# A change to a kernel

A Trainium2 kernel in raw Bass. Each change is traced through the code before it is run; then its result is given, and at the end why.

## The inputs

From the reference program:

~~~python
kernel_name = 'mk_macaron_d1_jaxref_r8_9a9d88'
~~~

The reference program's inputs, by name, type and shape:

~~~text
L0_attn_X: float32 [16, 256, 256]
L0_attn_Wq: float32 [256, 512]
L0_attn_Wk: float32 [256, 256]
L0_attn_Wv: float32 [256, 256]
L0_attn_Wo: float32 [512, 256]
L0_ffn_w_norm: float32 [256]
L0_ffn_w_router: float32 [256, 32]
L0_ffn_w_gate: float32 [32, 256, 176]
L0_ffn_w_up: float32 [32, 256, 176]
L0_ffn_w_down: float32 [32, 176, 256]
L0_ffn_sw_gate: float32 [256, 704]
L0_ffn_sw_up: float32 [256, 704]
L0_ffn_sw_down: float32 [704, 256]
L0_ffn_w_shared_gate: float32 [256, 1]
~~~

## The kernel

This version passes the check below. Parts that the changes do not touch are left out, as marked.

~~~python
from contextlib import ExitStack
import numpy as np
import concourse.bass as bass
from concourse import mybir
P = 128
F32 = mybir.dt.float32
F32R = mybir.dt.float32r
BF16 = mybir.dt.bfloat16
I32 = mybir.dt.int32
U32 = mybir.dt.uint32
ALU = mybir.AluOpType
ACT = mybir.ActivationFunctionType
AX = mybir.AxisListType
SEQS, SEQ, C = 16, 256, 256
T = SEQS * SEQ
KC = C // P
HEADS, KV_HEADS, HD = 16, 8, 32
REP = HEADS // KV_HEADS
E, TOPK, FE = 32, 4, 176
FS = 704
CAP = 128
LN_EPS, RMS_EPS = 1e-5, 1e-6
BLK = 512
NB = T // BLK
TJ = BLK // P
MT = 6
LAST = FS - 5 * P
GU = 2 * MT - 1
RW = E + 2
PAD = P
# ... lines 31 to 37 left out
HELD_X = 4
ZW = C + E
HELD_F = 3
TILES = T // P
# ... lines 42 to 44 left out
class Stage:
    def __init__(self, signals):
        self.signals = signals
# ... lines 48 to 54 left out
def split_matmul(nc, out, w_hi, w_lo, x_hi, x_lo, first, last):
    nc.tensor.matmul(out, w_hi, x_hi, start=first, stop=False)
    nc.tensor.matmul(out, w_lo, x_hi, start=False, stop=False)
    return nc.tensor.matmul(out, w_hi, x_lo, start=False, stop=last)
class SharedWeights:
    def __init__(self, nc, m, ins, sb, sem):
        self.ins, self.m, self.nc = ins, m, nc
# ... lines 62 to 105 stand in the diff
        dve.wait_ge(self.down_hi_made, 1)
        for hi, lo, raw in self.down_splits:
            dve.tensor_tensor(lo, raw, hi.bitcast(F32), ALU.subtract).then_inc(self.lo_made, 1)
        dve.tensor_copy(self.m.down_lo[LAST:P, MT - 1, :], self.m.zeros[LAST:P, 0:C]).then_inc(self.lo_made, 1)
class AttentionWeights:
    def __init__(self, nc, m, ins, sb, sem):
        self.ins, self.m = ins, m
# ... lines 113 to 115 left out
        self.loaded = sem("attention_loaded")
        self.hi_made = sem("attention_hi_made")
        self.splits = []
    def list_splits(self):
        m = self.m
        for k in range(KC):
            for group in range(2):
                for r in range(REP):
                    q = self.q[:, k, :].rearrange("p (g j r d) -> p g r j d", g=2, r=REP, d=HD)[:, group, r]
                    n = REP * group + r
                    hi = m.qk_hi[:, k, n, :].rearrange("p (j d) -> p j d", d=HD)
                    lo = m.qk_lo[:, k, n, :].rearrange("p (j d) -> p j d", d=HD)
# ... lines 128 to 131 left out
    def load_tables(self, sp):
        self.n_loads = 2 + 4 * 4 + 3
        for dst, src in ((self.m.cos[:], self.ins["cos"]), (self.m.sin[:], self.ins["sin"])):
            sp.dma_start(dst, src).then_inc(self.loaded, 16)
    def load_projections(self, sp):
        for dst, name in ((self.q, "Wq"), (self.k, "Wk"), (self.v, "Wv")):
            sp.dma_start(dst[:], self.ins[name].rearrange("(k p) n -> p k n", p=P)).then_inc(self.loaded, 16)
        wo = self.ins["Wo"].rearrange("(g j r d) n -> g r j d n", g=2, r=REP, d=HD)
        for group in range(2):
            for r in range(REP):
                for j in range(4):
                    sp.dma_start(self.m.o[j * HD:(j + 1) * HD, REP * group + r, :], wo[group, r, j]
                                 ).then_inc(self.loaded, 16)
    def high_part(self, act, n):
        if n == 0:
            act.wait_ge(self.loaded, 16 * self.n_loads)
        hi, lo, raw = self.splits[n]
        act.copy(hi, raw).then_inc(self.hi_made, 1)
    def low_part(self, dve, n):
        hi, lo, raw = self.splits[n]
        dve.wait_ge(self.hi_made, n + 1)
        dve.tensor_tensor(lo, raw, hi.bitcast(F32), ALU.subtract)
class Front:
    def __init__(self, nc, m, src, sb, sem):
        self.m, self.src = m, src
# ... lines 157 to 162 left out
        self.half = sb("half", [P, HELD_F, TJ], F32)
# ... lines 164 to 176 left out
    def load(self, sp, b):
        q = b % HELD_F
        sp.dma_start(self.blocks[q], self.src[bass.ds(b * BLK, BLK), :].rearrange("(j p) c -> p j c", p=P)
                     ).then_inc(self.x_loaded[q], 16)
    def step(self, dve, ins, apart=False):
# ... lines 182 to 191 left out
    def statistics(self, dve, b):
        for j in range(TJ):
            ins = self.read(dve, b, j)
        self.variances(dve, b, ins)
    def variances(self, dve, b, ins):
        q = b % HELD_F
        self.step(dve, ins, apart=True)
# ... lines 199 to 202 left out
        self.step(dve, dve.tensor_scalar(var_in[:, q, 0, :], var, LN_EPS, None, ALU.add))
        self.step(dve, dve.reciprocal(var_in[:, q, 1, :], var_in[:, q, 0, :]))
        self.step(dve, dve.tensor_tensor(var_in[:, q, 1, :], var_in[:, q, 1, :], var, ALU.mult))
        dve.tensor_scalar(var_in[:, q, 1, :], var_in[:, q, 1, :], RMS_EPS, None, ALU.add).then_inc(self.vars_ready, 1)
    def scales(self, pool, b):
        q = b % HELD_F
        pool.wait_ge(self.vars_ready, b + 1)
        pool.tensor_tensor(self.rstd[:, q], self.var_in[:, q], self.m.neg_half[:], ALU.pow).then_inc(self.rstd_ready, 1)
        pool.tensor_scalar(self.back[:, q], self.moments[:, q, :, 0], -1.0, None, ALU.mult)
        pool.wait_ge(self.rstd_ready, b + 1)
        pool.tensor_tensor(self.z_scale[:, q], self.rstd[:, q, 0], self.rstd[:, q, 1], ALU.mult)
        pool.tensor_scalar(self.half[:, q], self.rstd[:, q, 0], 0.5, None, ALU.mult).then_inc(self.factors_ready, 1)
        pool.wait_ge(self.factors_ready, b + 1)
# ... lines 216 to 297 stand in the diff
        def sb(name, shape, dt, scope=ctx):
            return scope.enter_context(nc.sbuf_tensor(f"{name}_{tag}", shape, dt))
        def psum(name, shape):
            return ctx.enter_context(nc.psum_tensor(f"{name}_{tag}", shape, F32))
        signals = []
        begun = {}
        def sem(name, total=0):
            if name not in m.shared:
                m.shared[name] = (nc.alloc_semaphore(name=name), total)
                signals.append(m.shared[name][0])
                begun[signals[-1]] = 0
            else:
                begun[m.shared[name][0]] = m.shared[name][1]
            return m.shared[name][0]
        def reached(engine, signal, value):
            engine.wait_ge(signal, begun.get(signal, 0) + value)
# ... lines 314 to 318 left out
        LEAD = 18
# ... lines 320 to 328 left out
        gathered_rows = sb("rows", [P, HELD_ROWS, ZW], F32)
# ... lines 330 to 335 left out
        weights, attention_weights = None, None
        with ExitStack() as until_routed:
# ... lines 338 to 342 left out
            if attention_next:
                weights = SharedWeights(nc, m, ins, lambda name, shape, dt: sb(name, shape, dt, until_routed), sem)
# ... lines 345 to 357 left out
        base = sb("base", [P, HELD_X, TJ, C], F32)
# ... lines 359 to 378 left out
        silu = sb("silu", [P, 2, BLK], F32)
        act_gu = sb("act_gu", [P, 2, BLK], F32)
        a_hi = sb("a_hi", [P, MT, BLK], F32R)
# ... lines 382 to 389 stand in the diff
        base = [base[:, n] for n in range(HELD_X)] + [base_fourth[:]]
        back = [x[:, 0], x[:, 1], spare[:, 0], spare[:, 1]]
        zT = [psum(f"zT{k}", [P, BLK]) for k in range(KC)]
        small = psum("small", [P, BLK])
        logits = small[:, 0:TJ * RW].rearrange("p (j e) -> p j e", e=RW)
        upto = small[:, 256:256 + P]
# ... lines 396 to 426 left out
        gu_ready = sem("gu_ready", GU * NB)
        silu_ready = sem("silu_ready", MT * NB)
        prod_ready = sem("prod_ready", MT * NB)
        a_hi_ready = sem("a_hi_ready", MT * NB)
        a_lo_ready = sem("a_lo_ready", MT * NB)
# ... lines 432 to 465 left out
        def pieces_beside(e):
            first = LEAD + 2 * e + e // 2
# ... lines 468 to 488 left out
        def make_z(r, pieces=range(TJ)):
# ... lines 490 to 493 left out
            for j in pieces:
                nc.scalar.activation(z[:, q, j, :], front.blocks[h][:, j, :], ACT.Identity,
                                     bias=front.z_shift[:, h, j:j + 1],
                                     scale=front.z_scale[:, h, j:j + 1]).then_inc(z_ready, 1)
        def x_hi_parts(r):
# ... lines 499 to 501 left out
            for k in range(KC):
                reached(act, zT_ready, r * KC + k + 1)
                nc.scalar.activation(x_hi[h][:, k, :], zT[k][:], ACT.Copy, scale=m.w_norm[:, k:k + 1]).then_inc(hi_ready, 1)
        def x_lo_parts(r):
            for k in range(KC):
                reached(dve, hi_ready, r * KC + k + 1)
                dve.scalar_tensor_tensor(out=x_lo[held(r)][:, k, :], in0=zT[k][:], scalar=m.w_norm[:, k:k + 1],
                                         in1=x_hi[held(r)][:, k, :].bitcast(F32), op0=ALU.mult,
                                         op1=ALU.subtract).then_inc(lo_ready, 1)
        def input_split(pe):
            reached(pe, lo_ready, KC)
        def on_sync(sp, before, following):
# ... lines 514 to 521 left out
            def store_z(r):
                reached(sp, z_ready, TJ * (r + 1))
                sp.dma_start(block_rows(m.z_rows, r)[:, :, 0:C], z[:, r % 2]).then_inc(z_stored[r % 2], 16)
            def store_probs(r):
                reached(sp, probs_ready, r + 1)
                sp.dma_start(block_rows(m.z_rows, r)[:, :, C:ZW], probs[:, r % 2]).then_inc(probs_stored[r % 2], 16)
            def store_base(r):
                reached(sp, base_ready, TJ * (r + 1))
                sp.dma_start(block_rows(acc, r), base[held(r)]).then_inc(base_stored, 16)
            def store_out(b):
# ... lines 532 to 535 left out
                sp.dma_start(block_rows(acc, b), base[held(b)]).then_inc(out_stored[held(b)], 16)
# ... lines 537 to 550 left out
            def load_gate_up(e):
                for half, name in enumerate(("w_gate", "w_up")):
                    sp.dma_start(w_gu[:, e % HELD_W, half, :, :], ins[name][e].rearrange("(p k) f -> p k f", k=KC)
                                 ).then_inc(w_gu_loaded[e % HELD_W], 16)
            def load_down(e):
                sp.dma_start(w_down[:, e % HELD_W, :, :], ins["w_down"][e].rearrange("(p k) n -> p k n", k=2)
                             ).then_inc(w_down_loaded[e % HELD_W], 16)
            def slot(b, f, r, s):
# ... lines 559 to 568 left out
                store_counts(r)
                if r == NB - 1:
                    load_ranks()
                if s is not None and s + 1 < NB:
# ... lines 573 to 579 stand in the diff
            if before:
                before.wait_stored(sp)
            if attention_weights:
                attention_weights.load_tables(sp)
# ... lines 584 to 590 left out
            for e in range(HELD_W):
                load_gate_up(e)
                load_down(e)
            for e in range(HELD_W, E):
# ... lines 595 to 597 left out
                load_down(e)
# ... lines 599 to 617 left out
        def on_gpsimd(pool, before, following):
            def make_base(r):
                q = r % HELD_F
                reached(pool, front.scales_ready, r + 1)
                if MERGED <= r < NB - 1:
                    reached(pool, out_stored[held(r)], 16)
                for j in range(TJ):
                    pool.tensor_scalar(base[held(r)][:, j, :], front.blocks[q][:, j, :], front.base_scale[:, q, j:j + 1],
                                       front.base_shift[:, q, j:j + 1], ALU.mult, ALU.add).then_inc(base_ready, 1)
            def gather(e):
# ... lines 628 to 630 left out
                pool.indirect_dma_start(
                    out=gathered_rows[:, n, :], out_offset=None, in_=m.z_rows,
                    in_offset=bass.IndirectOffsetOnAxis(ap=slots[:, e:e + 1], axis=0),
                    bounds_check=last_row, oob_is_err=False).then_inc(gathered[n], 16)
            def add(e):
                at_least(pool, added, 16 * e)
                reached(pool, y_scaled, e + 1)
                pool.indirect_dma_start(
                    out=acc, out_offset=bass.IndirectOffsetOnAxis(ap=slots[:, e:e + 1], axis=0),
# ... lines 640 to 645 stand in the diff
                make_base(0)
                make_base(1)
                make_base(2)
            else:
                make_base(0)
                front.scales(pool, 1)
                make_base(1)
                weights.high_down(pool)
                front.scales(pool, 2)
                make_base(2)
            for r in range(3, NB - 2):
                front.scales(pool, r)
                make_base(r)
            for r in range(NB - 2, NB):
                front.scales(pool, r)
            for r in range(NB - 2, NB):
                make_base(r)
            for q in range(2):
                reached(pool, z_stored[q], 16 * (NB // 2))
# ... lines 665 to 670 stand in the diff
            for e in range(E):
                add(e)
                if e + HELD_ROWS < E:
                    gather(e + HELD_ROWS)
        def on_tensor(pe, before, following):
            def turn_logits(r):
                reached(pe, lT_taken, r + 1)
                at_least(pe, counted, r)
                for j in range(TJ):
                    last = nc.tensor.transpose(logits[:, j, :], logitsT[0:RW, j * P:(j + 1) * P], m.ident[0:RW, 0:RW])
                last.then_inc(logits_ready, 1)
            def count(r):
                reached(pe, chosen_ready, r + 1)
                for j in range(TJ):
                    at = slice(j * E, (j + 1) * E)
                    for k in range(TOPK):
                        last = nc.tensor.matmul(upto[at, :], chosen[:, j * TOPK + k, :], m.upto[:], start=k == 0,
                                                stop=k == TOPK - 1)
                last.then_inc(pos_ready, 1)
            def tile_starts():
                reached(pe, counted, NB)
                reached(pe, rank_loaded, 16 * 4)
                nc.tensor.matmul(starts, m.earlier[:], rank[:, :, P - 1], start=True, stop=True).then_inc(starts_ready, 1)
            def find(r):
                reached(pe, in_tile_ready, 1)
                at_least(pe, lists_ready, r if r > 4 else r - 1)
                for n in range(4):
                    g, e = divmod(r * 4 + n, E8)
                    at = slice(g * TILES, (g + 1) * TILES)
                    last = nc.tensor.matmul(listed(r)[:, n, :], in_tile[at, e, :], rank[at, e, :], start=True, stop=True)
                last.then_inc(listed_ready, 1)
# ... lines 702 to 708 stand in the diff
                    elif (c - behind) % 2 == 0:
                        reached(pe, silu_ready, b * MT + (c - behind) // 2 + 1)
                    else:
                        reached(pe, prod_ready, b * MT + (c - behind) // 2 + 1)
                last = split_matmul(nc, gu_bank(b, c)[:], m.gu_hi[:, k, c, :], m.gu_lo[:, k, c, :],
# ... lines 714 to 716 left out
            def down_proj(b, j, mts):
                bank = down_bank(b, j)
                if mts[0] == 0:
# ... lines 720 to 725 left out
                    if weights and b == 0 and j == 0:
                        reached(pe, weights.lo_made, weights.total)
                at = slice(j * P, (j + 1) * P)
# ... lines 729 to 831 left out
            def turn_products(e):
                reached(pe, prod_done, e + 1)
                reached(pe, xT_copied, min(e + 2, E))
                for k in range(2):
                    last = nc.tensor.transpose(prodT_ps[:, k, :], prod[:, e % 2, k:FE:2], m.ident[:])
# ... lines 837 to 844 left out
                for k in range(2):
                    last = nc.tensor.matmul(y_ps, prodT[:, e % 2, k, :], w_down[:, n, k, :], start=k == 0, stop=k == 1)
                last.then_inc(y_ready, 1)
# ... lines 848 to 854 stand in the diff
                slot(b, *ROUTES[b])
            lead()
            turn_rows(0)
# ... lines 858 to 873 left out
        def on_scalar(act, before, following):
            def take_logits(r):
                reached(act, lT_ready, r + 1)
                at_least(act, logits_ready, r)
                nc.scalar.copy(logitsT[0:RW, :], zT[0][0:RW, :]).then_inc(lT_taken, 1)
            def exponentials(r):
# ... lines 880 to 884 left out
                nc.scalar.activation(warm[:], m.w_norm[:, 0:1], ACT.Silu).then_inc(warmed, 1)
            def silu_of(b, mt):
# ... lines 887 to 891 left out
                else:
                    nc.scalar.activation(silu[LAST:P, mt % 2, :], bank[0:LAST, :], ACT.Silu).then_inc(silu_ready, 1)
            def a_hi_part(b, mt):
# ... lines 895 to 897 left out
                nc.scalar.copy(a_hi[rows_, mt, :], act_gu[rows_, mt % 2, :]).then_inc(a_hi_ready, 1)
# ... lines 899 to 949 left out
            def followup(p):
                if p < LAST_PIECE:
                    b, i = piece_of(p)
                    if i < GU * HALVES and i % 4 == 1:
# ... lines 954 to 965 left out
                at_least(act, added, 16 * (e - HELD_Y + 1))
                nc.scalar.activation(y[:, e % HELD_Y, :], y_ps, ACT.Copy,
                                     scale=gathered_rows[:, e % HELD_ROWS, C + e:C + e + 1]).then_inc(y_scaled, 1)
# ... lines 969 to 978 stand in the diff
            for b in range(1, MERGED):
                slot(b, *ROUTES[b])
            for p in range(0, LEAD):
# ... lines 982 to 994 left out
        def on_vector(dve, before, following):
            def step(ins_, apart=False):
                front.step(dve, ins_, apart)
            def statistics(r):
                if r < NB:
                    front.statistics(dve, r)
# ... lines 1001 to 1031 left out
            def take_counts(r):
                reached(dve, pos_ready, r + 1)
                at_least(dve, counts_stored[r % 2], 16 * (r // 2))
                dve.tensor_copy(counts[:, r % 2, :], upto).then_inc(counted, 1)
# ... lines 1036 to 1046 left out
            def list_tiles():
# ... lines 1048 to 1050 left out
                dve.tensor_copy(rank[:, :, P - 1], m.tile_f[:].to_broadcast([P, E8])).then_inc(in_tile_ready, 1)
            def list_experts(r):
# ... lines 1053 to 1062 left out
                dve.scalar_tensor_tensor(out=slots[:, r * 4:(r + 1) * 4], in0=token[:, s], scalar=-float(P),
                                         in1=local[:, s], op0=ALU.add, op1=ALU.add).then_inc(lists_ready, 1)
# ... lines 1065 to 1075 left out
            def a_lo_part(b, mt):
                reached(dve, a_hi_ready, b * MT + mt + 1)
                if mt < MT - 1:
                    dve.tensor_tensor(a_lo[:, mt, :], act_gu[:, mt % 2, :], a_hi[:, mt, :].bitcast(F32),
                                      ALU.subtract).then_inc(a_lo_ready, 1)
                else:
                    dve.tensor_tensor(a_hi[LAST:P, mt, :], act_gu[0:LAST, mt % 2, :], a_hi[0:LAST, mt, :].bitcast(F32),
                                      ALU.subtract).then_inc(a_lo_ready, 1)
            def outputs(b, half):
# ... lines 1085 to 1092 left out
                for j in (2 * half, 2 * half + 1):
                    if b < MERGED or b == NB - 1:
                        under = base[h] if b < MERGED else back[b - MERGED]
                        dve.scalar_tensor_tensor(out=base[h][:, j, :], in0=down_bank(b, j), scalar=half_gate[:, b, j:j + 1],
                                                 in1=under[:, j, :], op0=ALU.mult, op1=ALU.add).then_inc(out_ready, 1)
# ... lines 1098 to 1100 left out
            def combine(b):
                reached(dve, reloaded[b - MERGED], 16)
                dve.tensor_tensor(base[held(b)], base[held(b)], back[b - MERGED], ALU.add).then_inc(combined, 1)
# ... lines 1104 to 1182 left out
            def followup(p):
# ... lines 1184 to 1188 left out
                if 1 <= p <= LAST_PIECE:
# ... lines 1190 to 1197 left out
                    for half in range(2):
                        if i == ends[half]:
                            outputs(b, half)
            def copy_rows(e):
                reached(dve, xT_ready, e + 1)
                at_least(dve, gu_done, e - 1)
                for k in range(KC):
                    last = dve.tensor_scalar(xT[:, e % 2, k, :], xT_ps[:, k, :], m.w_norm_pairs[:, k:k + 1], None,
# ... lines 1206 to 1212 left out
                reached(dve, prodT_ready, e + 1)
                at_least(dve, y_ready, e - 1)
                dve.tensor_copy(prodT[:, e % 2], prodT_ps).then_inc(prodT_copied, 1)
# ... lines 1216 to 1225 stand in the diff
            lead()
            copy_rows(0)
            for e in range(E):
                if e + 1 < E:
                    copy_rows(e + 1)
                first, *middle, last_piece = pieces_beside(e)
                followup(first)
# ... lines 1233 to 1253 left out
        stage.on_sync, stage.on_gpsimd, stage.on_tensor = on_sync, on_gpsimd, on_tensor
        stage.on_scalar, stage.on_vector = on_scalar, on_vector
        stage.two_banks_taken, stage.all_banks_taken = two_banks_taken, all_banks_taken
        stage.turn, stage.make_z, stage.x_hi_parts, stage.x_lo_parts = turn, make_z, x_hi_parts, x_lo_parts
        stage.front, stage.input_split = front, input_split
        return stage
def attention(nc, m, src, dst, before):
    ctx = ExitStack()
    with ctx:
        def sb(name, shape, dt):
            return ctx.enter_context(nc.sbuf_tensor(f"{name}_at", shape, dt))
        def psum(name, shape):
            return ctx.enter_context(nc.psum_tensor(f"{name}_at", shape, F32))
        signals = []
        def sem(name):
            signals.append(nc.alloc_semaphore(name=f"{name}_at"))
            return signals[-1]
        QT = SEQ // P
# ... lines 1272 to 1274 left out
        JH = 4
# ... lines 1276 to 1350 left out
        sp, pe, act, pool, dve = nc.sync, nc.tensor, nc.scalar, nc.gpsimd, nc.vector
        def load_norm(sp, b):
            q = b % HELD
            at_least(sp, stored[q], 16 * (b // HELD))
            sp.dma_start(xn[:, q], seq_rows(src, b)).then_inc(xn_loaded[q], 16)
# ... lines 1356 to 1366 left out
        def project(b, q, n, halves=(0, 1)):
# ... lines 1368 to 1373 left out
            for c in halves:
                for k in range(KC):
# ... lines 1376 to 1379 left out
                    else:
                        at = slice(c * P, (c + 1) * P)
# ... lines 1382 to 1412 left out
        def denominators(b, g):
            pe.wait_ge(summed, b * GROUPS + g + 1)
            at_least(pe, den_taken, b * GROUPS + g)
            for of_both in (False, True):
                for j in range(JH):
                    if of_both:
                        weights = both[:, g, j]
                    else:
                        weights = probs[:, QT * g, j].rearrange("p (r s) -> p r s", r=REP)[:, :, 0:P]
                    at = slice(of_both * P, (of_both + 1) * P)
# ... lines 1423 to 1425 left out
        def output(b):
# ... lines 1427 to 1429 left out
            for t in range(QT):
                for g in range(GROUPS):
                    if t == 0 and g == 1:
                        pe.wait_ge(y_lo_ready, b * GROUPS + GROUPS)
                    for r in range(REP):
                        at = slice(r * SEQ + t * P, r * SEQ + (t + 1) * P)
# ... lines 1436 to 1439 left out
        def tensor_slot(b, q, behind=True, ahead=True, further=True, following=None):
# ... lines 1441 to 1478 left out
        def aT_hi_part(b):
            act.wait_ge(aT_ready, b + 1)
            at_least(act, piece_ready, 4 * b)
            nc.scalar.copy(aT_hi[:], pj[0][:]).then_inc(aT_hi_ready, 1)
        def copy_v(b, q):
            act.wait_ge(piece_ready, 4 * b + 4)
            at_least(act, pv_done, UNITS * (b - 1))
            nc.scalar.copy(v[:, q], pj[PIECE_BANK[3]][:]).then_inc(v_copied, 1)
# ... lines 1487 to 1498 left out
        def take_values(b, g, engine=act, copy=nc.scalar.copy):
# ... lines 1500 to 1503 left out
            copy(pv_sb[:, g, :], pv[:]).then_inc(taken, 1)
        def y_hi_part(b, g, engine=act, copy=nc.scalar.copy):
            engine.wait_ge(y_ready, b * GROUPS + g + 1)
            at_least(engine, out_ready, b)
            copy(y_hi[:, g, :], y[:, g, :]).then_inc(y_hi_ready, 1)
        def scalar_slot(b, q, held, behind=True, ahead=True, further=True, following=None):
# ... lines 1510 to 1535 left out
        def root(b):
            pool.wait_ge(var_ready, b + 1)
            at_least(pool, a_ready, b)
            pool.tensor_tensor(rstd[:], var_in[:], m.neg_half[:, 0, 0:QT], ALU.pow).then_inc(rstd_ready, 1)
# ... lines 1540 to 1547 left out
        def rope_sum(b, q, n):
            c = 2 * ((n - 1) % PIECES)
            pool.wait_ge(sin_done, b * PIECES + n + 1)
            pool.tensor_tensor(roped[:, q, c:c + 2, :], by_cos[:, n], by_sin[:, n], ALU.add).then_inc(roped_ready, 1)
        def causal(b, u):
# ... lines 1553 to 1555 left out
            pool.affine_select(out=diag, in_=diag, compare_op=ALU.is_ge, fill=m.zero_reg, base=0,
                               pattern=[[0, JH], [0, REP], [1, P]], channel_multiplier=-1).then_inc(probs_ready, 1)
# ... lines 1558 to 1585 left out
        def statistics(b):
            q = b % HELD
            at_least(dve, shift_ready, b)
            dve.wait_ge(xn_loaded[q], 16 * (b // HELD + 1))
            for t in range(QT):
                ins = dve.bn_stats(stats[:, t, :], xn[:, q, t, :])
            ins.then_inc(stat, 1)
            wait_apart(dve, stat, b * 2 + 1, marks)
            for t in range(QT):
                ins = dve.bn_aggr(moments[:, t, :], stats[:, t, :])
            ins.then_inc(stat, 1)
            dve.wait_ge(stat, b * 2 + 2)
            dve.tensor_scalar(var_in[:], moments[:, :, 1], LN_EPS, None, ALU.add).then_inc(var_ready, 1)
# ... lines 1599 to 1608 left out
        def add_tiles(b, g):
# ... lines 1610 to 1613 left out
            first = probs[:, QT * g].rearrange("p j (r s) -> p j r s", r=REP)[:, :, :, P:SEQ]
# ... lines 1615 to 1635 left out
        def vector_slot(b, following=None):
            behind, further = b > 0, b + 2 < SEQS
# ... lines 1638 to 1754 left out
        def on_sync(sp, before, following):
            for b in range(SEQS):
                if b == SEQS - 4:
                    sp.wait_ge(o_lo_ready, 1)
                    for n in range(4):
                        sp.wait_ge(stored[n], 16)
                    for n in range(4, HELD):
                        sp.wait_ge(stored[n], 32)
                    for n in range(HELD_F):
                        following.front.load(sp, n)
                store(b)
                if b + HELD < SEQS:
                    load_norm(sp, b + HELD)
        def on_tensor(pe, before, following):
            before.two_banks_taken(pe)
            tensor_slot(0, 0, behind=False)
            with pe.Fori(0, SEQS // 2 - 2) as i:
                for q in range(2):
                    tensor_slot(i * 2 + (q + 1), 1 - q)
            tensor_slot(SEQS - 3, 1)
            tensor_slot(SEQS - 2, 0, further=False)
            tensor_slot(SEQS - 1, 1, ahead=False, further=False, following=following)
        def on_scalar(act, before, following):
            scalar_slot(0, 0, 2, behind=False)
            nc.scalar.copy(o_hi[:], m.o[:]).then_inc(o_hi_ready, 1)
            with act.Fori(0, (SEQS - 4) // HELD) as i:
                for n in range(1, HELD + 1):
                    scalar_slot(i * HELD + n, n % 2, (n + 2) % HELD)
            scalar_slot(SEQS - 3, 1, (SEQS - 1) % HELD)
            scalar_slot(SEQS - 2, 0, 0, further=False, following=following)
            scalar_slot(SEQS - 1, 1, 0, ahead=False, further=False, following=following)
        def on_gpsimd(pool, before, following):
            m.zero_reg = pool.to_reg(0.0)
            root(0)
            root(1)
            for n in range(PIECES):
                rope_sin(0, n)
                rope_sum(0, 0, n)
            gpsimd_slot(0, 0)
            with pool.Fori(0, SEQS // 2 - 2) as i:
                for q in range(2):
                    gpsimd_slot(i * 2 + (q + 1), 1 - q)
            gpsimd_slot(SEQS - 3, 1)
            gpsimd_slot(SEQS - 2, 0, further=False, following=following)
            gpsimd_last_slot(following)
        def on_vector(dve, before, following):
            vector_slot(0)
            dve.wait_ge(o_hi_ready, 1)
            dve.tensor_tensor(o_lo[:], m.o[:], o_hi[:].bitcast(F32), ALU.subtract).then_inc(o_lo_ready, 1)
            for b in range(1, SEQS - 3):
                vector_slot(b)
            for b in range(SEQS - 3, SEQS - 1):
                vector_slot(b, following)
            vector_last_slot(following)
# ... lines 1809 to 1817 left out
        stage.on_sync, stage.on_gpsimd, stage.on_tensor = on_sync, on_gpsimd, on_tensor
        stage.on_scalar, stage.on_vector = on_scalar, on_vector
        return stage
def build(nc, ins, out):
    m = Memory()
    ctx = ExitStack()
    with ctx:
        def sb(name, shape, dt):
            return ctx.enter_context(nc.sbuf_tensor(name, shape, dt))
        m.gu_hi = sb("gu_hi", [P, KC, GU, P], F32R)
        m.gu_lo = sb("gu_lo", [P, KC, GU, P], F32R)
        m.down_hi = sb("down_hi", [P, MT, C], F32R)
        m.down_lo = sb("down_lo", [P, MT, C], F32R)
        m.router_hi = sb("router_hi", [P, KC, P], F32R)
        m.router_lo = sb("router_lo", [P, KC, P], F32R)
# ... lines 1833 to 1837 left out
        m.w_norm = sb("w_norm", [P, KC], F32)
        m.w_norm_pairs = sb("w_norm_pairs", [P, KC], F32)
        m.zeros = sb("zeros", [P, ZW], F32)
        m.cos = sb("cos", [P, SEQ], F32)
        m.sin = sb("sin", [P, SEQ], F32)
        m.ident = sb("ident", [P, P], F32)
        m.upto = sb("upto", [P, P], BF16)
        m.earlier = sb("earlier", [P, P], BF16)
        m.slot_f = sb("slot_f", [P, P], F32)
        m.part_f = sb("part_f", [P, 1], F32)
        m.pad_f = sb("pad_f", [P, 1], F32)
        m.tile_f = sb("tile_f", [P, 1], F32)
        m.ones_f = sb("ones_f", [P, HD], F32)
        m.neg_half = sb("neg_half", [P, 2, TJ], F32)
        m.iota_e = sb("iota_e", [P, E], F32)
        m.z_rows = nc.dram_tensor("z_rows", [T + PAD, ZW], F32, kind="Internal").ap()
        m.counts = nc.dram_tensor("counts", [TILES, E, P], BF16, kind="Internal").ap()
        m.acc1 = nc.dram_tensor("acc1", [T + PAD, C], F32, kind="Internal").ap()
        m.x2 = nc.dram_tensor("x2", [T, C], F32, kind="Internal").ap()
        m.acc2 = out
        m.shared = {}
        def run(*stages):
            in_order = list(zip(stages, (None, *stages), (*stages[1:], None)))
            with nc.Block() as block:
                @block.sync
                def _(sp):
                    for stage, before, following in in_order:
                        stage.on_sync(sp, before, following)
                @block.gpsimd
                def _(pool):
                    for stage, before, following in in_order:
                        stage.on_gpsimd(pool, before, following)
                @block.tensor
                def _(pe):
                    for stage, before, following in in_order:
                        stage.on_tensor(pe, before, following)
                @block.scalar
                def _(act):
                    for stage, before, following in in_order:
                        stage.on_scalar(act, before, following)
                @block.vector
                def _(dve):
                    for stage, before, following in in_order:
                        stage.on_vector(dve, before, following)
        def tools(stack, signals, tag):
            def sem(name):
                signals.append(nc.alloc_semaphore(name=f"{name}_{tag}"))
                return signals[-1]
            return lambda name, shape, dt: stack.enter_context(nc.sbuf_tensor(f"{name}_{tag}", shape, dt)), sem
        fronts = Stage([])
        with ExitStack() as first:
            front = Front(nc, m, ins["X"], *tools(first, fronts.signals, "f1"))
            ffn_before = ffn(nc, m, "1", m.acc1, front, ins, attention_next=True)
        with ExitStack() as second:
            front = Front(nc, m, m.x2, *tools(second, fronts.signals, "f2"))
# ... lines 1893 to 1908 left out
def kernel(**inputs):
# ... lines 1910 to 1915 left out
    ins = {name: nc.dram_tensor(f"in_{name}", a.shape, mybir.dt.from_np(a.dtype), kind="ExternalInput").ap()
# ... lines 1917 to 1921 left out
~~~

## The check

Each version is built for the chip and then run in the instruction-level simulator with its race detector on. The run must end, and the outputs must be finite and agree with the reference within bounds. A version can fail by a data race, a semaphore race, a deadlock, NaN or inf, wrong values, a read of memory that it has not written, or a refusal by the build. The simulator fills memory that was never written with NaN and refuses most reads of bytes that still belong to an earlier tile.

## Change 1, to the kernel above

~~~diff
--- before.py
+++ after.py
@@ -62,44 +62,43 @@
         self.gate = sb("raw_gate", [P, KC, FS], F32)
         self.up = sb("raw_up", [P, KC, FS], F32)
         self.down = sb("raw_down", [P, MT, C], F32)
-        self.gu_loaded = sem("raw_gu_loaded")
+        self.gate_loaded = sem("raw_gate_loaded")
+        self.up_loaded = sem("raw_up_loaded")
         self.down_loaded = sem("raw_down_loaded")
         self.hi_made = sem("shared_hi_made")
         self.down_hi_made = sem("shared_down_hi_made")
         self.lo_made = sem("shared_lo_made")
         self.gu_splits, self.down_splits = [], []
-        g, u = self.gate[:], self.up[:]
-        for c in range(GU):
-            mt = c // 2
-            if mt < MT - 1:
-                src = (g, u)[c % 2][:, :, mt * P:(mt + 1) * P]
-                self.gu_splits.append((m.gu_hi[:, :, c, :], m.gu_lo[:, :, c, :], src))
-            else:
-                for half, src in enumerate((g, u)):
-                    at = slice(half * LAST, (half + 1) * LAST)
-                    self.gu_splits.append((m.gu_hi[:, :, c, at], m.gu_lo[:, :, c, at], src[:, :, mt * P:FS]))
+        for half, raw in enumerate((self.gate[:], self.up[:])):
+            for mt in range(MT - 1):
+                c = 2 * mt + half
+                self.gu_splits.append((m.gu_hi[:, :, c, :], m.gu_lo[:, :, c, :], raw[:, :, mt * P:(mt + 1) * P]))
+            at = slice(half * LAST, (half + 1) * LAST)
+            self.gu_splits.append((m.gu_hi[:, :, GU - 1, at], m.gu_lo[:, :, GU - 1, at], raw[:, :, (MT - 1) * P:FS]))
         self.down_splits.append((m.down_hi[:, 0:MT - 1, :], m.down_lo[:, 0:MT - 1, :], self.down[:, 0:MT - 1, :]))
         self.down_splits.append((m.down_hi[0:LAST, MT - 1, :], m.down_lo[0:LAST, MT - 1, :],
                                  self.down[0:LAST, MT - 1, :]))
         self.gu_total = len(self.gu_splits)
         self.total = self.gu_total + len(self.down_splits) + 1
     def load_gate(self, sp):
-        sp.dma_start(self.gate[:], self.ins["sw_gate"].rearrange("(k p) f -> p k f", p=P)).then_inc(self.gu_loaded, 16)
-    def load_rest(self, sp):
-        sp.dma_start(self.up[:], self.ins["sw_up"].rearrange("(k p) f -> p k f", p=P)).then_inc(self.gu_loaded, 16)
+        sp.dma_start(self.gate[:], self.ins["sw_gate"].rearrange("(k p) f -> p k f", p=P)).then_inc(self.gate_loaded, 16)
+    def load_up(self, sp):
+        sp.dma_start(self.up[:], self.ins["sw_up"].rearrange("(k p) f -> p k f", p=P)).then_inc(self.up_loaded, 16)
+    def load_down(self, sp):
         sp.dma_start(self.down[:, 0:MT - 1, :], self.ins["sw_down"][0:(MT - 1) * P, :].rearrange("(c p) n -> p c n", p=P)
                      ).then_inc(self.down_loaded, 16)
         for at in (slice(0, LAST), slice(LAST, P)):
             sp.dma_start(self.down[at, MT - 1, :], self.ins["sw_down"][(MT - 1) * P:FS, :]).then_inc(self.down_loaded, 16)
-    def high_gate_up(self, act):
-        act.wait_ge(self.gu_loaded, 32)
-        for hi, lo, raw in self.gu_splits:
+    def high_gate_up(self, act, first, behind):
+        act.wait_ge(self.gate_loaded if behind <= MT else self.up_loaded, 16)
+        for hi, lo, raw in self.gu_splits[first:behind]:
             act.copy(hi, raw).then_inc(self.hi_made, 1)
     def high_down(self, pool):
         pool.wait_ge(self.down_loaded, 48)
         pool.tensor_copy(self.m.down_hi[:], self.down[:]).then_inc(self.down_hi_made, 1)
-    def low_gate_up(self, dve):
-        for n, (hi, lo, raw) in enumerate(self.gu_splits):
+    def low_gate_up(self, dve, first, behind):
+        for n in range(first, behind):
+            hi, lo, raw = self.gu_splits[n]
             dve.wait_ge(self.hi_made, n + 1)
             dve.tensor_tensor(lo, raw, hi.bitcast(F32), ALU.subtract).then_inc(self.lo_made, 1)
     def low_down(self, dve):
@@ -216,82 +215,85 @@
         pool.tensor_tensor(self.z_shift[:, q], self.back[:, q], self.z_scale[:, q], ALU.mult)
         pool.tensor_tensor(self.base_shift[:, q], self.back[:, q], self.half[:, q], ALU.mult)
         pool.tensor_scalar(self.base_scale[:, q], self.half[:, q], 1.0, None, ALU.add).then_inc(self.scales_ready, 1)
-def setup(nc, m, ins, front, weights, scratch):
-    ctx = ExitStack()
-    with ctx:
-        def sem(name):
-            return ctx.enter_context(nc.semaphore(name))
-        raw_router = scratch[:, 0, 0:KC * P].rearrange("p (k n) -> p k n", k=KC)
-        zeros = m.zeros
-        whole = scratch[:, 1, :].bitcast(I32)
-        iota_i, slot_i = whole[:, 0:E], whole[:, P:2 * P]
-        part_i, tile_i = whole[:, 2 * P:2 * P + 1], whole[:, 3 * P:3 * P + 1]
-        tile_made = sem("tile_made")
-        loaded = sem("setup_loaded")
-        made = sem("setup_made")
-        cleared = sem("setup_cleared")
-        hi_made = sem("setup_hi_made")
-        with nc.Block() as block:
-            @block.sync
-            def _(sp):
-                sp.wait_ge(made, 1)
-                sp.dma_start(raw_router[:, :, 0:E], ins["w_router"].rearrange("(k p) n -> p k n", p=P)).then_inc(loaded, 16)
-                sp.dma_start(raw_router[:, :, E:E + 1], ins["w_sgate"].rearrange("(k p) n -> p k n", p=P),
-                             allow_slow_non_contiguous=True).then_inc(loaded, 16)
-                for k in range(KC):
-                    sp.dma_start(m.w_norm[:, k:k + 1], ins["w_norm"][k * P:(k + 1) * P].rearrange("(p a) -> p a", a=1),
-                                 allow_slow_non_contiguous=True).then_inc(loaded, 16)
-                sp.dma_start(m.w_norm_pairs[:], ins["w_norm"].rearrange("(p k) -> p k", k=KC)).then_inc(loaded, 16)
-                front.load(sp, 0)
-                weights.load_gate(sp)
-                front.load(sp, 1)
-                weights.load_rest(sp)
-                sp.wait_ge(made, 2)
-                for rows in (m.z_rows, m.acc1, m.acc2):
-                    sp.dma_start(rows[T:T + PAD, :], zeros[:, 0:rows.shape[1]]).then_inc(cleared, 16)
-                sp.wait_ge(cleared, 3 * 16)
-                sp.wait_ge(loaded, (3 + KC) * 16)
-            @block.gpsimd
-            def _(pool):
-                pool.memset(raw_router, 0.0).then_inc(made, 1)
-                pool.memset(zeros[:], 0.0).then_inc(made, 1)
-                pool.iota(iota_i, [[1, E]], base=0, channel_multiplier=0).then_inc(made, 1)
-                pool.iota(slot_i, [[1, P]], base=0, channel_multiplier=0).then_inc(made, 1)
-                pool.iota(part_i, [[0, 1]], base=0, channel_multiplier=1).then_inc(made, 1)
-                pool.memset(m.ident[:], 0.0).then_inc(made, 1)
-                pool.memset(m.upto[:], 1.0).then_inc(made, 1)
-                pool.memset(m.earlier[:], 0.0).then_inc(made, 1)
-                pool.memset(m.neg_half[:], -0.5).then_inc(made, 1)
-                pool.memset(m.ones_f[:], 1.0).then_inc(made, 1)
-                pool.wait_ge(made, 10)
-                for g in range(4):
-                    at = slice(g * TILES, (g + 1) * TILES)
-                    pool.memset(m.earlier[at, at], 1.0).then_inc(made, 1)
-                pool.wait_ge(made, 14)
-                pool.affine_select(out=m.ident[:], in_=m.ident[:], compare_op=ALU.not_equal, fill=1.0, base=0,
-                                   pattern=[[-1, P]], channel_multiplier=1)
-                pool.affine_select(out=m.upto[:], in_=m.upto[:], compare_op=ALU.is_ge, fill=0.0, base=0,
-                                   pattern=[[1, P]], channel_multiplier=-1)
-                pool.affine_select(out=m.earlier[:], in_=m.earlier[:], compare_op=ALU.is_gt, fill=0.0, base=0,
-                                   pattern=[[1, P]], channel_multiplier=-1)
-                front.scales(pool, 0)
-            @block.scalar
-            def _(act):
-                act.wait_ge(loaded, (3 + KC) * 16)
-                act.copy(m.router_hi[:], raw_router).then_inc(hi_made, 1)
-            @block.vector
-            def _(dve):
-                dve.wait_ge(made, 5)
-                dve.tensor_copy(m.iota_e[:], iota_i)
-                dve.tensor_copy(m.slot_f[:], slot_i)
-                dve.tensor_copy(m.part_f[:], part_i)
-                dve.tensor_scalar(m.pad_f[:], part_i, T + 1.0, None, ALU.add)
-                dve.tensor_scalar(tile_i, part_i, TILES - 1, None, ALU.bitwise_and).then_inc(tile_made, 1)
-                dve.wait_ge(tile_made, 1)
-                dve.tensor_scalar(m.tile_f[:], tile_i, 1.0, None, ALU.add)
-                dve.wait_ge(hi_made, 1)
-                dve.tensor_tensor(m.router_lo[:], raw_router, m.router_hi[:].bitcast(F32), ALU.subtract)
-                front.statistics(dve, 0)
+def setup(nc, m, ins, front, weights, scratch, sem):
+    raw_router = scratch[:, 0, 0:KC * P].rearrange("p (k n) -> p k n", k=KC)
+    zeros = m.zeros
+    whole = scratch[:, 1, :].bitcast(I32)
+    iota_i, slot_i = whole[:, 0:E], whole[:, P:2 * P]
+    part_i, tile_i = whole[:, 2 * P:2 * P + 1], whole[:, 3 * P:3 * P + 1]
+    tile_made = sem("tile_made")
+    loaded = sem("setup_loaded")
+    made = sem("setup_made")
+    cleared = sem("setup_cleared")
+    hi_made = sem("setup_hi_made")
+    constants = sem("constants")
+    router_made = sem("router_made")
+    def on_sync(sp):
+        sp.wait_ge(made, 1)
+        sp.dma_start(raw_router[:, :, 0:E], ins["w_router"].rearrange("(k p) n -> p k n", p=P)).then_inc(loaded, 16)
+        sp.dma_start(raw_router[:, :, E:E + 1], ins["w_sgate"].rearrange("(k p) n -> p k n", p=P),
+                     allow_slow_non_contiguous=True).then_inc(loaded, 16)
+        for k in range(KC):
+            sp.dma_start(m.w_norm[:, k:k + 1], ins["w_norm"][k * P:(k + 1) * P].rearrange("(p a) -> p a", a=1),
+                         allow_slow_non_contiguous=True).then_inc(loaded, 16)
+        sp.dma_start(m.w_norm_pairs[:], ins["w_norm"].rearrange("(p k) -> p k", k=KC)).then_inc(loaded, 16)
+        front.load(sp, 0)
+        weights.load_gate(sp)
+        front.load(sp, 1)
+        weights.load_up(sp)
+        weights.load_down(sp)
+        sp.wait_ge(made, 2)
+        for rows in (m.z_rows, m.acc1, m.acc2):
+            sp.dma_start(rows[T:T + PAD, :], zeros[:, 0:rows.shape[1]]).then_inc(cleared, 16)
+    def on_gpsimd(pool):
+        pool.memset(raw_router, 0.0).then_inc(made, 1)
+        pool.memset(zeros[:], 0.0).then_inc(made, 1)
+        pool.iota(iota_i, [[1, E]], base=0, channel_multiplier=0).then_inc(made, 1)
+        pool.iota(slot_i, [[1, P]], base=0, channel_multiplier=0).then_inc(made, 1)
+        pool.iota(part_i, [[0, 1]], base=0, channel_multiplier=1).then_inc(made, 1)
+        pool.memset(m.ident[:], 0.0).then_inc(made, 1)
+        pool.memset(m.upto[:], 1.0).then_inc(made, 1)
+        pool.memset(m.earlier[:], 0.0).then_inc(made, 1)
+        pool.memset(m.neg_half[:], -0.5).then_inc(made, 1)
+        pool.memset(m.ones_f[:], 1.0).then_inc(made, 1)
+        pool.wait_ge(made, 10)
+        for g in range(4):
+            at = slice(g * TILES, (g + 1) * TILES)
+            pool.memset(m.earlier[at, at], 1.0).then_inc(made, 1)
+        pool.wait_ge(made, 14)
+        pool.affine_select(out=m.ident[:], in_=m.ident[:], compare_op=ALU.not_equal, fill=1.0, base=0,
+                           pattern=[[-1, P]], channel_multiplier=1).then_inc(constants, 1)
+        pool.affine_select(out=m.upto[:], in_=m.upto[:], compare_op=ALU.is_ge, fill=0.0, base=0,
+                           pattern=[[1, P]], channel_multiplier=-1).then_inc(constants, 1)
+        pool.affine_select(out=m.earlier[:], in_=m.earlier[:], compare_op=ALU.is_gt, fill=0.0, base=0,
+                           pattern=[[1, P]], channel_multiplier=-1).then_inc(constants, 1)
+        front.scales(pool, 0)
+    def on_scalar(act):
+        act.wait_ge(loaded, (3 + KC) * 16)
+        act.copy(m.router_hi[:], raw_router).then_inc(hi_made, 1)
+    def on_vector(dve):
+        dve.wait_ge(made, 5)
+        dve.tensor_copy(m.iota_e[:], iota_i)
+        dve.tensor_copy(m.slot_f[:], slot_i)
+        dve.tensor_copy(m.part_f[:], part_i)
+        dve.tensor_scalar(m.pad_f[:], part_i, T + 1.0, None, ALU.add)
+        dve.tensor_scalar(tile_i, part_i, TILES - 1, None, ALU.bitwise_and).then_inc(tile_made, 1)
+        dve.wait_ge(tile_made, 1)
+        dve.tensor_scalar(m.tile_f[:], tile_i, 1.0, None, ALU.add)
+        dve.wait_ge(hi_made, 1)
+        dve.tensor_tensor(m.router_lo[:], raw_router, m.router_hi[:].bitcast(F32), ALU.subtract).then_inc(router_made, 1)
+        front.statistics(dve, 0)
+    def on_tensor(pe):
+        pe.wait_ge(constants, 3)
+    def router_split(pe):
+        pe.wait_ge(router_made, 1)
+    def rows_cleared(pool):
+        pool.wait_ge(cleared, 3 * 16)
+    begin = Stage([])
+    begin.on_sync, begin.on_gpsimd, begin.on_tensor = on_sync, on_gpsimd, on_tensor
+    begin.on_scalar, begin.on_vector = on_scalar, on_vector
+    begin.router_split, begin.rows_cleared = router_split, rows_cleared
+    return begin
 def ffn(nc, m, tag, acc, front, ins, attention_next=False):
     ctx = ExitStack()
     with ctx:
@@ -382,8 +384,7 @@
         a_lo = sb("a_lo", [P, MT - 1, BLK], F32R)
         rank = sb("rank", [P, E8, P], BF16)
         absent = sb("absent", [P, 2, 4], F32)
-        if attention_next:
-            setup(nc, m, ins, front, weights, act_gu)
+        begin = setup(nc, m, ins, front, weights, act_gu, sem) if attention_next else None
         spare = w_gu[:].rearrange("p n a k f -> p (n a k f)")[:, 0:2 * TJ * C].rearrange("p (q j c) -> p q j c", q=2, j=TJ)
         x_hi = [x_hi[:, n] for n in range(HELD_X - 1)] + [x_hi_third[:], x_hi_fourth[:]]
         x_lo = [x_lo[:, n] for n in range(HELD_X - 1)] + [x_lo_third[:], x_lo_fourth[:]]
@@ -573,7 +574,8 @@
                     store_z(s + 1)
                 store_probs(r)
                 store_out(b)
-            if not before:
+            if begin:
+                begin.on_sync(sp)
                 load_x(2)
             store_z(0)
             store_z(1)
@@ -640,6 +642,8 @@
                     in_=y[:, e % HELD_Y, :], in_offset=None, compute_op=ALU.add,
                     bounds_check=last_row, oob_is_err=True).then_inc(added, 16)
             last_row = pool.to_reg(T + PAD - 1)
+            if begin:
+                begin.on_gpsimd(pool)
             if before:
                 front.scales(pool, 2)
                 before.last_output(pool)
@@ -665,6 +669,8 @@
                 reached(pool, probs_stored[q], 16 * (NB // 2))
             for b in range(MERGED):
                 reached(pool, out_stored[held(b)], 16)
+            if begin:
+                begin.rows_cleared(pool)
             for e in range(HELD_ROWS):
                 gather(e)
             reached(pool, base_stored, 16 * (NB - MERGED))
@@ -702,7 +708,7 @@
             def gate_up(b, c, k):
                 if k == 0:
                     if weights and b == 0:
-                        reached(pe, weights.lo_made, c + 1 if c < GU - 1 else weights.gu_total)
+                        reached(pe, weights.lo_made, MT + c // 2 + 1)
                     behind = 3 if b < MERGED else 2
                     if c < behind:
                         at_least(pe, prod_ready, MT * b)
@@ -848,7 +854,9 @@
             if before:
                 slot_behind(*ROUTES[0])
             else:
+                begin.on_tensor(pe)
                 turn(0)
+                begin.router_split(pe)
                 router(0)
                 slot(0, *ROUTES[0])
             for b in range(1, MERGED):
@@ -969,10 +977,12 @@
             if before:
                 slot_behind(*ROUTES[0])
             else:
+                begin.on_scalar(act)
+                weights.high_gate_up(act, 0, MT)
                 make_z(0)
+                weights.high_gate_up(act, MT, MT + 3)
                 x_hi_parts(0)
-                if weights:
-                    weights.high_gate_up(act)
+                weights.high_gate_up(act, MT + 3, 2 * MT)
                 take_logits(0)
                 make_z(1)
                 slot(0, *ROUTES[0])
@@ -1216,10 +1226,12 @@
             if before:
                 slot_behind(*ROUTES[0])
             else:
+                begin.on_vector(dve)
+                weights.low_gate_up(dve, 0, MT)
                 statistics(1)
+                weights.low_gate_up(dve, MT, MT + 3)
                 x_lo_parts(0)
-                if weights:
-                    weights.low_gate_up(dve)
+                weights.low_gate_up(dve, MT + 3, 2 * MT)
                 slot(0, *ROUTES[0])
             for b in range(1, MERGED):
                 slot(b, *ROUTES[b])
~~~

### Trace

1. Hunks in order.
   - `SharedWeights`: `gu_loaded` becomes `gate_loaded` and `up_loaded`. `gu_splits` is reordered, all gate parts then all up parts. `load_rest` becomes `load_up` and `load_down`. The high and low passes take ranges.
   - `setup`: loses its own `nc.Block()`, becomes per-engine functions, and gains `constants` and `router_made`. Its scratch is still `act_gu`.
   - `ffn`: `begin = setup(...)`, or None for the second call.
   - Sync: `begin.on_sync(sp)` before `load_x(2)`. GpSimd: `begin.on_gpsimd(pool)` after `last_row`, and `rows_cleared` before the gathers.
   - Tensor: new `lo_made` threshold, `begin.on_tensor`, `begin.router_split`.
   - Scalar and vector: the splits are interleaved with `make_z`, `x_hi_parts`, `statistics(1)` and `x_lo_parts`.

2. Split list. MT=6, GU=11, LAST=704-640=64. For half 0, mt 0..4 give indices 0..4 with c=0,2,4,6,8; index 5 is columns 0:64 of c=10. For half 1, indices 6..10 have c=1,3,5,7,9; index 11 is columns 64:128 of c=10. The raw slices are 128 wide, and 640:704 is 64 wide, matching `at`. All 11 chunks are filled; `gu_total` is 12 and `total` is 15, as before.

3. Does `MT + c // 2 + 1` cover each chunk? c=0 waits for 7 and needs 1. c=1 waits for 7 and index 6 is the seventh, exact. c=5 waits for 9 and index 8 is the ninth. c=9 waits for 11, index 10. c=10 waits for 12, both halves. Each split covers both k. `lo_made` is incremented only by the vector engine, in list order, so the count names the chunk. The high part follows too, because each low part waited `hi_made` n+1.

4. Loads. `high_gate_up(act, 0, 6)` has behind=6, so it waits `gate_loaded` 16 and reads only gate. (6,9) and (9,12) wait `up_loaded` 16 and read only up. One DMA feeds each semaphore, so 16 is its full count, which the Trainium skill (DMA: Bandwidth & Descriptors) says means that the data has landed. The vector engine's raw reads follow through `hi_made`. `down_loaded` still has three DMAs and a wait of 48.

5. The removed block ended the setup before any main work, so here each product now has to rest on some other wait, new or already there. Tensor reads `m.ident`, `m.upto` and `m.earlier`: each final `affine_select` increments `constants`, and `pe.wait_ge(constants, 3)` needs all three before `turn(0)`. The earlier memsets are covered by the pool's waits at 10 and 14; 10 increments precede the first and 4 the second.

6. Router weights. `router_hi` is written by scalar with `hi_made`; vector waits it, writes `router_lo` and increments `router_made`; tensor waits that before `router(0)`. `turn(0)` comes earlier, but it transposes z and needs `ident`, which step 5 covers. Closed by `pe.wait_ge(router_made, 1)`.

7. `m.w_norm`: two router DMAs, two `w_norm` DMAs and one pairs DMA make 5*16=80, equal to (3+KC)*16. Scalar waits 80 before everything, so its `scale=m.w_norm` in `x_hi_parts` is safe. Vector reads `w_norm` in `x_lo_parts` after `hi_ready` from scalar, and it waited setup's `hi_made` earlier too. `w_norm_pairs` in `copy_rows` is behind the same wait. The wait that sync lost is replaced.

8. Vector-made constants: `iota_e`, `slot_f`, `part_f`, `pad_f` and `tile_f` carry no increment of their own. Could a later vector read be unsafe? The Trainium skill (VectorE: DVE Perf Modes) warns that the drain does not make a same-engine read-after-write safe; a semaphore or one intervening op removes the stale read. Here `router_lo` follows with an increment, tensor waits it, and the chain logits, `take_logits`, `logits_ready` leads to the routing. The statistics steps also wait on later vector instructions. `tile_f` itself comes after the explicit `tile_made` wait on `tile_i`. Reads in `list_tiles` are far behind all of these.

9. `m.zeros`: pool writes it with the second `made`. Sync waits 2 before clearing the pad rows; vector waited 5 before `low_down` reads it. `neg_half` and `ones_f` are increments 9 and 10, which pool itself waits before `front.scales(pool, 0)`; tensor's `constants` wait lies behind them too.

10. Scratch reuse: `act_gu` holds `raw_router` and the integer tables. The main work rewrites it in slot 0 after gate-up matmuls. Those wait `lo_made` of at least 7, issued by vector after `router_lo` and every integer table read; scalar's read of `raw_router` precedes setup's `hi_made`, which vector waited. The DMA writes precede scalar's read. Whichever engine writes the product, it follows `silu_ready` and so this chain. No overlap remains.

11. Pad rows: three DMAs on `cleared`, formerly waited by sync. They write rows T to T+PAD of `z_rows`, `acc1` and `acc2`, while the stores address blocks below T. `rows_cleared` waits 48 on pool before the first `gather(e)`; the adds and the second stage's pool work follow in the same program. Closed by `pool.wait_ge(cleared, 3 * 16)`.

12. Can the interleaving deadlock? Sync waits only for pool memsets before its loads. Vector's `on_vector` waits pool and scalar's router copy; that copy needs only loads. `statistics(0)` yields `vars_ready`, then pool yields `scales_ready`. Scalar splits 0..5, then `make_z(0)` waits for that, and vector does not hold it back because `statistics(0)` precedes `low_gate_up(0, 6)`. Tensor then turns; scalar splits 6..8 and does `x_hi_parts`. Vector's low 6..8 needs scalar's 6..8, issued before `x_hi_parts`. `x_lo_parts` follows, tensor runs `router(0)`, scalar has split 9..11 and reaches `take_logits(0)`. Vector's last three need only scalar's last three. There is no cycle.

13. Build state: all `on_*` functions of the second ffn meet `begin` as None only under `if begin`, or in the `else` of `if before`. The new semaphores go through ffn's `sem`, so `signals` holds them. They last longer than the old scoped ones; the Trainium skill gives 256 per core, and the total cannot be formed, because its lines are left out. `front.statistics` is still traced for blocks 0, 1, ... in order. No new SBUF tensor is added.

14. Semaphore races: `made` rises from pool only, `hi_made` from scalar only, `constants` from pool only; `loaded` and `cleared` are waited at full totals. No wait mixes producers.

15. Forecast: a pass. The riskiest new access is tensor's use of constants and router weights without the block barrier, closed by the `constants` and `router_made` waits. The pad-row gather is closed by `rows_cleared`. Remaining doubt is in the unprinted lines, semaphore totals and memory aliasing among them.

Verdict before the run: it passes the check (chance of passing: 85 in 100).

### Result

The version passed the check.

## Why change 1 passed

A near version failed with a semaphore race:

~~~text
SemaphoreRace: Activation (I-7054) waits for semaphore $109 raw_gu_loaded >= 16, which can be met by SP (I-59) (incremented it to 16) and also by SP (I-61) (incremented it to 32): on hardware the wait may pass after either.
~~~

From that version to this one:

~~~diff
--- before.py
+++ after.py
@@ -63,5 +63,6 @@
         self.up = sb("raw_up", [P, KC, FS], F32)
         self.down = sb("raw_down", [P, MT, C], F32)
-        self.gu_loaded = sem("raw_gu_loaded")
+        self.gate_loaded = sem("raw_gate_loaded")
+        self.up_loaded = sem("raw_up_loaded")
         self.down_loaded = sem("raw_down_loaded")
         self.hi_made = sem("shared_hi_made")
@@ -81,7 +82,7 @@
         self.total = self.gu_total + len(self.down_splits) + 1
     def load_gate(self, sp):
-        sp.dma_start(self.gate[:], self.ins["sw_gate"].rearrange("(k p) f -> p k f", p=P)).then_inc(self.gu_loaded, 16)
+        sp.dma_start(self.gate[:], self.ins["sw_gate"].rearrange("(k p) f -> p k f", p=P)).then_inc(self.gate_loaded, 16)
     def load_up(self, sp):
-        sp.dma_start(self.up[:], self.ins["sw_up"].rearrange("(k p) f -> p k f", p=P)).then_inc(self.gu_loaded, 16)
+        sp.dma_start(self.up[:], self.ins["sw_up"].rearrange("(k p) f -> p k f", p=P)).then_inc(self.up_loaded, 16)
     def load_down(self, sp):
         sp.dma_start(self.down[:, 0:MT - 1, :], self.ins["sw_down"][0:(MT - 1) * P, :].rearrange("(c p) n -> p c n", p=P)
@@ -90,5 +91,5 @@
             sp.dma_start(self.down[at, MT - 1, :], self.ins["sw_down"][(MT - 1) * P:FS, :]).then_inc(self.down_loaded, 16)
     def high_gate_up(self, act, first, behind):
-        act.wait_ge(self.gu_loaded, 16 if behind <= MT else 32)
+        act.wait_ge(self.gate_loaded if behind <= MT else self.up_loaded, 16)
         for hi, lo, raw in self.gu_splits[first:behind]:
             act.copy(hi, raw).then_inc(self.hi_made, 1)
~~~

The place where the near version broke was the early start of the gate split. The kernel before the change waited `self.gu_loaded` at 32, the full total of both weight DMAs, before reading either. Change 1 lets scalar split gate before up is needed, so it must know that gate alone has landed. `act.wait_ge(self.gate_loaded if behind <= MT else self.up_loaded, 16)` does that: `load_gate` is the only increment of `gate_loaded` and `load_up` the only one of `up_loaded`. The range (0, 6) reads only gate; (6, 9) and (9, 12) read only up.

The near version kept one `gu_loaded` and waited 16 for gate. Its message says that wait can be met by SP (I-59), to 16, and by SP (I-61), to 32; these are likely the gate and up DMAs.

The rule is in the message and in the Trainium skill (DMA: Bandwidth & Descriptors): completion is not FIFO per issuing engine, and with two DMAs in flight on one semaphore a wait can pass before the first has fully landed. On a chip the near version could split stale gate bytes (not run).

The lost block's other orderings now rest on the `constants` and `router_made` waits, on the `cleared` wait moved to pool, and on waits that were already there, such as scalar's on `loaded` and vector's on setup's `hi_made`.

The trace in hindsight. The forecast was right. Step 4 decided it: "One DMA feeds each semaphore, so 16 is its full count" names the point on which the near version failed. The recounts agree: 12 gate and up splits and a `total` of 15; thresholds 7, 7, 9, 11 and 12 for c = 0, 1, 5, 9 and 10; 80 on `loaded`, 48 on `cleared`, 10 and 4 on `made`. Step 10 (the writers of `act_gu`), step 8 (the readers of the vector-made constants) and step 13 (the semaphore total) rest partly on left-out lines. The pass settles those doubts for the simulator and the build, not for the chip.

To carry over. When a wait for two DMAs on one semaphore is split so that work starts after the first, check that each DMA has its own semaphore, or that the second DMA's increment is ordered after that wait or after the first DMA's increments: otherwise a partial count does not say which DMA landed. When a block that ended the setup is removed, list each product and find the wait that now covers its first reader.
